# Equivariant graph convolution: node norm, edge gather, windowed scatter, gating, residual

A Trainium2 kernel in raw Bass, and a series of changes to it. Each change is traced through the code, then its result is given.

`setup` loads weights and edge tables and derives, for each window of three 128-edge tiles, the least `dst` (`base`), and over all windows the greatest width (`span`). `node_stage` normalises the nodes, writes a linear map of them to the DRAM `table`, and starts `acc` with the self term. In `edge_pass` `gpsimd` gathers source rows, the tensor engine makes edge weights, the vector engine forms messages and one-hots, and matmuls sum each window and apply a second linear map, whose result the vector engine adds into `acc`; counted semaphores order the engines within a block, and the end of each block orders one stage before the next. `further_passes` repeats the edge work with windows moved by 64 nodes when `span` is 64 or more. `finish_stage` transposes `acc`, applies the sigmoid gate and adds the residual.

## The inputs

The reference program's inputs, by name, type and shape:

~~~text
x: float32 [12500, 160]
src: int32 [200000]
dst: int32 [200000]
edge_attr_4: float32 [200000, 4]
edge_attr_64: float32 [200000, 64]
node_vec1: float32 [12500, 1]
L0_gnn_lin1_ws: float32 [64, 64]
L0_gnn_lin1_wv: float32 [32, 32]
L0_gnn_fc_w1: float32 [64, 64]
L0_gnn_fc_w2: float32 [64, 224]
L0_gnn_sc_ws: float32 [64, 96]
L0_gnn_sc_wv: float32 [32, 32]
L0_gnn_lin2_ws: float32 [96, 96]
L0_gnn_lin2_wv: float32 [128, 32]
~~~

## The kernel

This version passes the check below.

~~~python
import math
from contextlib import ExitStack
import concourse.bass as bass
from concourse import mybir
F32 = mybir.dt.float32
I32 = mybir.dt.int32
ALU = mybir.AluOpType
ACT = mybir.ActivationFunctionType
AX = mybir.AxisListType
P = 128
NODES, EDGES, FEAT = 12500, 200000, 160
NS, NV, HID, WNUM = 64, 32, 64, 224
VEC = 3 * NV
OUTS = 96
NODE_TILES = -(-NODES // P)
NODES_PAD = NODE_TILES * P
GROUP = 7
NODE_ITERS = NODE_TILES // (2 * GROUP)
assert NODE_ITERS * 2 * GROUP == NODE_TILES
TILES_W = 3
SLOTS = 64
STEP_TILES = 2 * TILES_W
PAIRS = STEP_TILES // 2
STEPS = -(-EDGES // (STEP_TILES * P))
STEPS += STEPS % 2
ITERS = STEPS // 2
TILES = (STEPS + 1) * STEP_TILES
WINDOWS = 2 * (STEPS + 1)
ACC_COLS = NODES_PAD + SLOTS
PASSES = -(-NODES // SLOTS)
M_C, M_A, M_B, M_D, M_F, MSG = 0, 96, 160, 224, 320, 416
W_AB, W_C, W_F, W_D = 0, 128, 160, 192
TURNED_AT = (0, 192, 96)
HALF = 160
BANK = 512
SC_S = 1.0 / math.sqrt(64.0)
SC_V = 1.0 / math.sqrt(32.0)
LIN2 = 0.25 / math.sqrt(HID)
LIN2_S = LIN2 / math.sqrt(96.0)
LIN2_V = LIN2 / math.sqrt(128.0)
def build(nc, x, a_t, src_t, dst_t, ea_t, es_t, lin1_ws, lin1_wv, fc_w1, fc_w2, sc_ws, sc_wv,
          lin2_ws, lin2_wv, y):
    table = nc.dram_tensor("h_table", (NODES_PAD, FEAT), F32, kind="Internal").ap()
    ctx = ExitStack()
    with ctx:
        def sb(name, shape, dt=F32):
            return ctx.enter_context(nc.sbuf_tensor(name, shape, dt))
        k = dict(
            ident=sb("ident", [P, P]), iota=sb("iota", [P, SLOTS]),
            wv=sb("wv", [P, 5, OUTS]), ws=sb("ws", [P, 3, OUTS]),
            fc1=sb("fc1", [P, P]), fc2=sb("fc2", [P, WNUM]),
            l1s=sb("l1s", [NS, NS]), l1v=sb("l1v", [VEC, VEC]),
            scs=sb("scs", [NS, OUTS]), scv=sb("scv", [VEC, OUTS]),
            a=sb("a", [P, NODE_TILES]),
            src=sb("src_sb", [P, TILES], I32), ea=sb("ea", [P, TILES, 4]),
            rel=sb("rel", [P, TILES]),
            base=sb("base", [1, 2 + WINDOWS], I32), span=sb("span", [1, 1], I32),
            acc=sb("acc", [OUTS, 2, ACC_COLS]),
        )
        setup(nc, k, a_t, src_t, dst_t, ea_t, lin1_ws, lin1_wv, fc_w1, fc_w2, sc_ws, sc_wv,
              lin2_ws, lin2_wv)
        node_stage(nc, k, x, table)
        with ExitStack() as inner:
            bufs = edge_buffers(nc, inner)
            edge_pass(nc, k, bufs, table, es_t, "first")
            further_passes(nc, k, bufs, table, es_t)
        finish_stage(nc, k, x, y)
def setup(nc, k, a_t, src_t, dst_t, ea_t, lin1_ws, lin1_wv, fc_w1, fc_w2, sc_ws, sc_wv,
          lin2_ws, lin2_wv):
    chunks = [(c, min(P, WINDOWS - c)) for c in range(0, WINDOWS, P)]
    nch = len(chunks)
    with ExitStack() as ctx:
        def sb(name, shape, dt=F32):
            return ctx.enter_context(nc.sbuf_tensor(name, shape, dt))
        def sem(name):
            return ctx.enter_context(nc.semaphore(name))
        dst_i = sb("dst_i", [P, TILES], I32)
        least = sb("least", [P, WINDOWS])
        most = sb("most", [P, WINDOWS])
        ends = sb("ends", [P, 2, nch])
        width = sb("width", [P, 2])
        diag = sb("diag", [P, nch, P])
        base_all = sb("base_all", [P, WINDOWS])
        ones = sb("ones", [P, P])
        turned = [ctx.enter_context(nc.psum_tensor(f"turned{n}", [P, nch, P], F32)) for n in range(2)]
        spread = ctx.enter_context(nc.psum_tensor("spread", [P, 2 * BANK], F32))
        s_zero = sem("zeroed")
        s_ident = sem("ident_ready")
        s_w = sem("weights_in")
        s_dst = sem("dst_in")
        s_tab = sem("tables_in")
        s_ends = sem("window_ends_ready")
        s_turned = sem("ends_turned")
        s_diag = sem("diag_ready")
        s_spread = sem("bases_spread")
        s_width = sem("width_ready")
        s_wturned = sem("width_turned")
        s_chain = sem("vector_chain")
        block = ctx.enter_context(nc.Block())
        loads = []
        @block.sync
        def _(sp):
            sp.dma_start(dst_i[:, :], dst_t).then_inc(s_dst, 16)
            sp.wait_ge(s_zero, 4)
            wv, ws = k["wv"], k["ws"]
            to = [
                (k["fc1"][0:64, 0:64], fc_w1), (k["fc1"][64:128, 64:128], fc_w1),
                (k["fc2"][0:64, :], fc_w2), (k["fc2"][64:128, :], fc_w2),
                (k["l1s"][:, :], lin1_ws), (k["scs"][:, :], sc_ws),
                (ws[64:128, 0, :], lin2_ws[0:64, :]),
                (ws[32:64, 1, :], lin2_ws[64:96, :]), (ws[32:64, 2, :], lin2_ws[64:96, :]),
                (ws[64:96, 2, :], lin2_ws[64:96, :]),
            ]
            for c in range(3):
                d = slice(NV * c, NV * c + NV)
                to += [(k["l1v"][d, d], lin1_wv), (k["scv"][d, d], sc_wv)]
                to += [(wv[0:64, c, d], lin2_wv[0:64, :])]
                o1, o2 = [n for n in range(3) if n != c]
                to += [(wv[64:96, c, NV * o2:NV * o2 + NV], lin2_wv[96:128, :]),
                       (wv[96:128, c, NV * o1:NV * o1 + NV], lin2_wv[96:128, :])]
            to += [(wv[0:32, 3, 32:64], lin2_wv[64:96, :]), (wv[32:64, 3, 64:96], lin2_wv[64:96, :]),
                   (wv[64:96, 4, 0:32], lin2_wv[64:96, :])]
            for dst, of in to:
                sp.dma_start(dst, of).then_inc(s_w, 16)
            loads.append(len(to))
            sp.wait_ge(s_tab, 48)
        @block.scalar
        def _(act):
            act.dma_start(k["src"][:, :], src_t).then_inc(s_tab, 16)
            act.dma_start(k["ea"][:, :, :], ea_t).then_inc(s_tab, 16)
            act.dma_start(k["a"][:, :], a_t).then_inc(s_tab, 16)
        @block.gpsimd
        def _(pool):
            pool.memset(k["ident"][:, :], 0.0).then_inc(s_ident, 1)
            pool.wait_ge(s_ident, 1)
            pool.affine_select(out=k["ident"][:, :], in_=k["ident"][:, :], compare_op=ALU.not_equal,
                               fill=1.0, base=0, pattern=[[-1, P]], channel_multiplier=1)\
                .then_inc(s_ident, 1)
            pool.iota(k["iota"][:, :], pattern=[[1, SLOTS]], base=0, channel_multiplier=0,
                      allow_small_or_imprecise_dtypes=True).then_inc(s_ident, 1)
            pool.memset(ones[:, :], 1.0).then_inc(s_ident, 1)
            pool.memset(k["acc"][:, :, NODES_PAD:ACC_COLS], 0.0).then_inc(s_ident, 1)
        @block.vector
        def _(dve):
            for t in ("wv", "ws"):
                dve.memset(k[t][:, :, :], 0.0).then_inc(s_zero, 1)
            dve.memset(k["fc1"][:, :], 0.0).then_inc(s_zero, 1)
            dve.memset(k["l1v"][:, :], 0.0)
            dve.memset(k["scv"][:, :], 0.0).then_inc(s_zero, 1)
            dve.memset(ends[:, :, :], 0.0).then_inc(s_chain, 1)
            dve.wait_ge(s_dst, 16)
            dve.tensor_copy(k["rel"][:, :], dst_i[:, :]).then_inc(s_chain, 1)
            dve.wait_ge(s_chain, 2)
            by_window = k["rel"][:, :].rearrange("p (w t) -> p w t", t=TILES_W)
            dve.tensor_reduce(least[:, :], by_window, axis=AX.X, op=ALU.min).then_inc(s_ends, 1)
            dve.tensor_reduce(most[:, :], by_window, axis=AX.X, op=ALU.max).then_inc(s_ends, 1)
            dve.wait_ge(s_turned, 2)
            for n, op in ((0, ALU.min), (1, ALU.max)):
                for j, (_, m) in enumerate(chunks):
                    dve.tensor_reduce(ends[0:m, n, j:j + 1], turned[n][0:m, j, :], axis=AX.X, op=op)\
                       .then_inc(s_chain, 1)
            dve.wait_ge(s_chain, 2 + 2 * nch)
            dve.wait_ge(s_ident, 3)
            for j in range(nch):
                last = dve.tensor_scalar(diag[:, j, :], k["ident"][:, :], ends[:, 0, j:j + 1], None, ALU.mult)
                last.then_inc(s_diag, 1)
            dve.tensor_sub(ends[:, 1, :], ends[:, 1, :], ends[:, 0, :]).then_inc(s_chain, 1)
            dve.wait_ge(s_chain, 3 + 2 * nch)
            dve.tensor_reduce(width[:, 0:1], ends[:, 1, :], axis=AX.X, op=ALU.max).then_inc(s_width, 1)
            dve.wait_ge(s_spread, 1)
            dve.tensor_copy(base_all[:, :], spread[:, 0:WINDOWS]).then_inc(s_chain, 1)
            dve.memset(k["base"][:, 0:2], NODES_PAD)
            dve.wait_ge(s_chain, 4 + 2 * nch)
            dve.tensor_copy(k["base"][:, 2:2 + WINDOWS], base_all[0:1, :])
            dve.tensor_tensor(by_window, by_window,
                              base_all[:, :].unsqueeze(2).broadcast_to([P, WINDOWS, TILES_W]),
                              ALU.subtract)
            dve.wait_ge(s_wturned, 1)
            dve.tensor_reduce(width[0:1, 1:2], spread[0:1, 2 * BANK - P:2 * BANK], axis=AX.X, op=ALU.max)\
               .then_inc(s_chain, 1)
            dve.wait_ge(s_chain, 5 + 2 * nch)
            dve.tensor_copy(k["span"][:, :], width[0:1, 1:2])
            dve.wait_ge(s_w, 16 * loads[0])
            dve.tensor_scalar_mul(k["l1s"][:, :], k["l1s"][:, :], SC_S)
            dve.tensor_scalar_mul(k["l1v"][:, :], k["l1v"][:, :], SC_V)
            dve.tensor_scalar_mul(k["scs"][:, :], k["scs"][:, :], SC_S)
            dve.tensor_scalar_mul(k["scv"][:, :], k["scv"][:, :], SC_V)
            wv, ws = k["wv"], k["ws"]
            dve.tensor_scalar_mul(ws[:, :, :], ws[:, :, :], LIN2_S).then_inc(s_chain, 1)
            dve.tensor_scalar_mul(wv[:, :, :], wv[:, :, :], LIN2_V).then_inc(s_chain, 1)
            dve.wait_ge(s_chain, 7 + 2 * nch)
            dve.tensor_scalar_mul(ws[32:64, 1:3, :], ws[32:64, 1:3, :], 1.0 / math.sqrt(3.0))
            dve.tensor_scalar_mul(ws[64:96, 2, :], ws[64:96, 2, :], 1.0 / math.sqrt(3.0))
            half = 1.0 / math.sqrt(2.0)
            for c in range(3):
                o1, o2 = [n for n in range(3) if n != c]
                for row, d, i in ((64, o1, o2), (96, o2, o1)):
                    w = wv[row:row + 32, c, NV * i:NV * i + NV]
                    plus = (d, c) == ((i + 1) % 3, (i + 2) % 3)
                    dve.tensor_scalar_mul(w, w, half if plus else -half)
        @block.tensor
        def _(pe):
            pe.wait_ge(s_ident, 2)
            for n, ends_of in enumerate((least, most)):
                pe.wait_ge(s_ends, n + 1)
                for j, (c, m) in enumerate(chunks):
                    last = pe.transpose(turned[n][0:m, j, :], ends_of[:, c:c + m], k["ident"][:, :])
                last.then_inc(s_turned, 1)
            pe.wait_ge(s_ident, 4)
            pe.wait_ge(s_diag, nch)
            for j, (c, m) in enumerate(chunks):
                last = pe.matmul(spread[:, c:c + m], ones[:, :], diag[:, j, 0:m], start=True, stop=True)
            last.then_inc(s_spread, 1)
            pe.wait_ge(s_width, 1)
            pe.wait_ge(s_chain, 4 + 2 * nch)
            pe.transpose(spread[0:1, 2 * BANK - P:2 * BANK], width[:, 0:1], k["ident"][:, :])\
              .then_inc(s_wturned, 1)
def node_stage(nc, k, x, table):
    TURN = 2 * GROUP
    x_v = x.rearrange("(t p) f -> p t f", p=P)
    table_v = table.rearrange("(t p) f -> p t f", p=P)
    with ExitStack() as ctx:
        def sb(name, shape, dt=F32):
            return ctx.enter_context(nc.sbuf_tensor(name, shape, dt))
        def sem(name):
            return ctx.enter_context(nc.semaphore(name))
        def pb(name):
            return ctx.enter_context(nc.psum_tensor(name, [P, BANK], F32))
        xin = sb("xin", [P, TURN, FEAT])
        stats = sb("stats", [P, TURN, 6])
        mv = sb("mv", [P, TURN, 2])
        std = sb("std", [P, TURN])
        rstd = sb("rstd", [P, TURN])
        shift = sb("shift", [P, TURN])
        h = sb("h", [P, TURN, FEAT])
        hts = sb("hts", [NS, 2, P])
        htv = sb("htv", [VEC, 2, P])
        rows = sb("rows", [P, TURN, FEAT])
        ps_t = [pb(f"node_turned{n}") for n in range(2)]
        ps_r = [pb(f"node_rows{n}") for n in range(2)]
        ps_s = [pb(f"node_self{n}") for n in range(2)]
        x_in = [sem(f"x_in{g}") for g in range(2)]
        stats_ok = sem("stats_ready")
        stats_seen = sem("stats_seen")
        mv_ok = sem("mean_var_ready")
        var_ok = sem("var_ready")
        std_ok = sem("std_ready")
        rstd_ok = sem("rstd_ready")
        shift_ok = sem("shift_ready")
        h_ok = sem("h_ready")
        turned = sem("h_turned")
        ht_ok = sem("hT_ready")
        lin_ok = sem("linear1_done")
        rows_ok = sem("rows_ready")
        self_ok = sem("self_kept")
        out_done = [sem(f"rows_out{g}") for g in range(2)]
        block = ctx.enter_context(nc.Block())
        def load(sp, turn, g):
            sp.dma_start(xin[:, g * GROUP:(g + 1) * GROUP, :],
                         x_v[:, bass.ds(turn * TURN + g * GROUP, GROUP), :]).then_inc(x_in[g], 16)
        @block.sync
        def _(sp):
            for g in range(2):
                load(sp, 0, g)
            with sp.Fori(0, NODE_ITERS - 1) as i:
                for g in range(2):
                    sp.wait_ge(h_ok, i * TURN + (g + 1) * GROUP)
                    load(sp, i + 1, g)
        @block.gpsimd
        def _(pool):
            with pool.Fori(0, NODE_ITERS) as i:
                for g in range(2):
                    pool.wait_ge(rows_ok, i * TURN + (g + 1) * GROUP)
                    pool.dma_start(table_v[:, bass.ds(i * TURN + g * GROUP, GROUP), :],
                                   rows[:, g * GROUP:(g + 1) * GROUP, :]).then_inc(out_done[g], 16)
            for g in range(2):
                pool.wait_ge(out_done[g], 16 * NODE_ITERS)
        @block.vector
        def _(dve):
            with dve.Fori(0, NODE_ITERS) as i:
                for g in range(2):
                    grp = slice(g * GROUP, (g + 1) * GROUP)
                    dve.wait_ge(x_in[g], 16 * i + 16)
                    for t in range(g * GROUP, (g + 1) * GROUP):
                        dve.bn_stats(stats[:, t, :], xin[:, t, :]).then_inc(stats_ok, 1)
                    dve.wait_ge(stats_ok, i * TURN + (g + 1) * GROUP)
                    dve.sem_inc(stats_seen, 1)
                    for t in range(g * GROUP, (g + 1) * GROUP):
                        dve.bn_aggr(mv[:, t, :], stats[:, t, :]).then_inc(mv_ok, 1)
                    dve.wait_ge(mv_ok, i * TURN + (g + 1) * GROUP)
                    dve.tensor_scalar_add(std[:, grp], mv[:, grp, 1], 1e-5).then_inc(var_ok, 1)
                for g in range(2):
                    grp = slice(g * GROUP, (g + 1) * GROUP)
                    dve.wait_ge(std_ok, 2 * i + g + 1)
                    dve.reciprocal(rstd[:, grp], std[:, grp]).then_inc(rstd_ok, 1)
                    dve.wait_ge(rstd_ok, 2 * i + g + 1)
                    dve.scalar_tensor_tensor(out=shift[:, grp], in0=mv[:, grp, 0], scalar=-1.0,
                                             in1=rstd[:, grp], op0=ALU.mult, op1=ALU.mult)\
                       .then_inc(shift_ok, 1)
                def row(t):
                    dve.wait_ge(lin_ok, i * TURN + t + 1)
                    dve.tensor_scalar(rows[:, t, :], ps_r[t % 2][:, 0:FEAT],
                                      k["a"][:, bass.ds(i * TURN + t, 1)], None, ALU.mult)\
                       .then_inc(rows_ok, 1)
                for t in range(TURN):
                    dve.wait_ge(turned, i * TURN + t + 1)
                    dve.tensor_copy(hts[:, t % 2, :], ps_t[t % 2][0:NS, 0:P])
                    dve.tensor_copy(htv[:, t % 2, :], ps_t[t % 2][0:VEC, P:2 * P]).then_inc(ht_ok, 1)
                    if t:
                        row(t - 1)
                row(TURN - 1)
                dve.wait_ge(out_done[0], 16 * i + 16)
                dve.wait_ge(out_done[1], 16 * i + 16)
        @block.scalar
        def _(act):
            with act.Fori(0, NODE_ITERS) as i:
                for g in range(2):
                    grp = slice(g * GROUP, (g + 1) * GROUP)
                    act.wait_ge(var_ok, 2 * i + g + 1)
                    act.activation(std[:, grp], std[:, grp], ACT.Sqrt).then_inc(std_ok, 1)
                def keep(t):
                    act.wait_ge(lin_ok, i * TURN + t + 1)
                    act.activation(k["acc"][:, :, bass.ds((i * TURN + t) * P, P)],
                                   ps_s[t % 2][0:OUTS, 0:2 * P].rearrange("p (a n) -> p a n", a=2),
                                   ACT.Copy).then_inc(self_ok, 1)
                for t in range(TURN):
                    if t % GROUP == 0:
                        act.wait_ge(shift_ok, 2 * i + t // GROUP + 1)
                    act.activation(h[:, t, :], xin[:, t, :], ACT.Relu, bias=shift[:, t:t + 1],
                                   scale=rstd[:, t:t + 1]).then_inc(h_ok, 1)
                    if t >= 2:
                        keep(t - 2)
                keep(TURN - 2)
                keep(TURN - 1)
        @block.tensor
        def _(pe):
            with pe.Fori(0, NODE_ITERS) as i:
                def turn(t):
                    pe.wait_ge(h_ok, i * TURN + t + 1)
                    pe.transpose(ps_t[t % 2][0:VEC, P:2 * P], h[:, t, NS:FEAT], k["ident"][:, :])
                    pe.transpose(ps_t[t % 2][0:NS, 0:P], h[:, t, 0:NS], k["ident"][:, :])\
                      .then_inc(turned, 1)
                turn(0)
                for t in range(TURN):
                    if t + 1 < TURN:
                        turn(t + 1)
                    pe.wait_ge(ht_ok, i * TURN + t + 1)
                    if t >= 2:
                        pe.wait_ge(rows_ok, i * TURN + t - 1)
                        pe.wait_ge(self_ok, i * TURN + t - 1)
                    hs, hv = hts[:, t % 2, :], htv[:, t % 2, :]
                    pe.matmul(ps_r[t % 2][:, 0:NS], hs, k["l1s"][:, :], start=True, stop=True)
                    pe.matmul(ps_r[t % 2][:, NS:FEAT], hv, k["l1v"][:, :], start=True, stop=True)
                    pe.matmul(ps_s[t % 2][0:OUTS, 0:P], k["scv"][:, :], hv, start=True, stop=True)
                    pe.matmul(ps_s[t % 2][0:OUTS, P:2 * P], k["scs"][:, :], hs, start=True, stop=True)\
                      .then_inc(lin_ok, 1)
                pe.wait_ge(rows_ok, i * TURN + TURN)
                pe.wait_ge(self_ok, i * TURN + TURN)
def edge_buffers(nc, ctx):
    def sb(name, shape, dt=F32):
        return ctx.enter_context(nc.sbuf_tensor(name, shape, dt))
    def pb(name, banks=1):
        return ctx.enter_context(nc.psum_tensor(name, [P, banks * BANK], F32))
    def sem(name):
        return ctx.enter_context(nc.semaphore(name))
    return dict(
        idx=sb("idx", [P, 2, STEP_TILES], I32),
        rows=sb("gathered", [P, 2, STEP_TILES, FEAT]),
        est=sb("edge_scalars", [P, 2, PAIRS * P]),
        hid=sb("hidden", [P, 2, PAIRS * P]),
        hot=sb("onehot", [P, STEP_TILES, SLOTS]),
        s=sb("weighted_onehot", [P, 2, STEP_TILES, 4, SLOTS]),
        msg=sb("messages", [P, 2, 2, MSG]),
        sums=sb("sums", [P, 2, 2 * HALF]),
        turned=sb("sums_turned", [P, 2, 3, P]),
        zeros=sb("zeros", [P, 3 * P]),
        w_ps=pb("weights_ps", 4), sum_ps=[pb("sums_ps_a"), pb("sums_ps_b")],
        ht_ps=pb("hidden_or_turned_ps"), out_ps=pb("out_ps"),
        zeroed=sem("zeros_ready"), primed=sem("pipeline_primed"),
        est_in=[sem(f"edge_scalars_in{u}") for u in range(2)],
        idx_ok=sem("indices_ready"), gathers_begun=sem("gathers_begun"),
        rows_in=[sem(f"rows_gathered{u}") for u in range(2)],
        hid_mm=sem("hidden_product_done"), hid_ok=sem("hidden_ready"),
        w_mm=sem("weights_done"),
        hot_ok=sem("onehot_ready"), s_ok=sem("weighted_onehot_ready"),
        msg_ok=sem("messages_ready"),
        sum_mm=sem("window_summed"), sum_ok=sem("sums_copied"),
        turn_mm=sem("sums_turned_ps"), turn_ok=sem("sums_turned_copied"),
        out_mm=sem("linear2_done"), out_added=sem("window_added"),
    )
EDGE_SEMS = ("zeroed", "primed", "est_in", "idx_ok", "gathers_begun", "rows_in", "hid_mm", "hid_ok", "w_mm", "hot_ok",
             "s_ok", "msg_ok", "sum_mm", "sum_ok", "turn_mm", "turn_ok", "out_mm", "out_added")
def edge_pass(nc, k, b, table, es_t, name):
    with ExitStack() as ctx:
        block = ctx.enter_context(nc.Block(name=f"edges_{name}"))
        def load_scalars(sp, step, u):
            sp.dma_start(b["est"][:, u, :], es_t[bass.ds(step, 1), :, :].rearrange("s p e -> p (s e)"))\
              .then_inc(b["est_in"][u], 16)
        @block.sync
        def _(sp):
            for u in range(2):
                load_scalars(sp, u, u)
            with sp.Fori(0, ITERS - 1) as i:
                for u in range(2):
                    sp.wait_ge(b["hid_mm"], 2 * i + u + 1)
                    load_scalars(sp, 2 * i + 2 + u, u)
            sp.wait_ge(b["hid_mm"], STEPS - 1)
            load_scalars(sp, STEPS, 0)
            sp.wait_ge(b["est_in"][0], 16 * (ITERS + 1))
        @block.gpsimd
        def _(pool):
            pool.memset(b["zeros"][:, :], 0.0).then_inc(b["zeroed"], 1)
            def gather(step, u, nth):
                pool.tensor_copy(b["idx"][:, u, :], k["src"][:, bass.ds(step * STEP_TILES, STEP_TILES)])\
                    .then_inc(b["idx_ok"], 1)
                pool.wait_ge(b["idx_ok"], nth)
                pool.sem_inc(b["gathers_begun"], 1)
                for t in range(STEP_TILES):
                    pool.indirect_dma_start(
                        b["rows"][:, u, t, :], None, table[:, :],
                        bass.IndirectOffsetOnAxis(ap=b["idx"][:, u, t:t + 1], axis=0))\
                        .then_inc(b["rows_in"][u], 16)
            for u in range(2):
                gather(u, u, u + 1)
            with pool.Fori(0, ITERS - 1) as i:
                for u in range(2):
                    pool.wait_ge(b["msg_ok"], (2 * i + u) * PAIRS + PAIRS)
                    gather(2 * i + 2 + u, u, 2 * i + u + 3)
        @block.scalar
        def _(act):
            def hidden(u, n):
                act.wait_ge(b["hid_mm"], n)
                act.activation(b["hid"][:, u, :], b["ht_ps"][:, 0:PAIRS * P], ACT.Silu,
                               scale=1.0 / math.sqrt(64.0)).then_inc(b["hid_ok"], 1)
            def copy_sums(half, window):
                act.wait_ge(b["sum_mm"], window + 1)
                act.activation(b["sums"][:, half, :], b["sum_ps"][half][:, 0:2 * HALF], ACT.Copy)\
                   .then_inc(b["sum_ok"], 1)
            def copy_turned(half, flush):
                act.wait_ge(b["turn_mm"], flush)
                act.activation(b["turned"][:, half, :, :],
                               b["ht_ps"][:, 0:3 * P].rearrange("p (a n) -> p a n", a=3), ACT.Copy)\
                   .then_inc(b["turn_ok"], 1)
            act.wait_ge(b["zeroed"], 1)
            act.activation(b["turned"][:, 0, :, :],
                           b["zeros"][:, :].rearrange("p (a n) -> p a n", a=3), ACT.Copy)\
               .then_inc(b["primed"], 1)
            act.activation(b["sums"][:, 1, :], b["zeros"][:, 0:2 * HALF], ACT.Copy)\
               .then_inc(b["sum_ok"], 1)
            hidden(0, 1)
            with act.Fori(0, ITERS) as i:
                for u in range(2):
                    step = 2 * i + u
                    copy_turned(1, 2 * step + 1)
                    hidden(1 - u, step + 2)
                    copy_sums(0, 2 * step)
                    copy_turned(0, 2 * step + 2)
                    copy_sums(1, 2 * step + 1)
            copy_turned(1, 2 * STEPS + 1)
        @block.vector
        def _(dve):
            def onehots(step, u, nth):
                dve.tensor_tensor(
                    b["hot"][:, :, :],
                    k["iota"][:, :].unsqueeze(1).broadcast_to([P, STEP_TILES, SLOTS]),
                    k["rel"][:, bass.ds(step * STEP_TILES, STEP_TILES)].unsqueeze(2)
                    .broadcast_to([P, STEP_TILES, SLOTS]), ALU.is_equal).then_inc(b["hot_ok"], 1)
                dve.wait_ge(b["hot_ok"], nth)
                dve.tensor_tensor(
                    b["s"][:, u, :, :, :],
                    b["hot"][:, :, :].unsqueeze(2).broadcast_to([P, STEP_TILES, 4, SLOTS]),
                    k["ea"][:, bass.ds(step * STEP_TILES, STEP_TILES), :].unsqueeze(3)
                    .broadcast_to([P, STEP_TILES, 4, SLOTS]), ALU.mult).then_inc(b["s_ok"], 1)
            def messages(u, p, slot, pair):
                dve.wait_ge(b["w_mm"], pair + 1)
                m = b["msg"][:, slot, :, :]
                w = b["w_ps"][:, 2 * slot * BANK:(2 * slot + 2) * BANK].rearrange("p (t c) -> p t c", t=2)
                g = b["rows"][:, u, 2 * p:2 * p + 2, :]
                dve.tensor_tensor(
                    m[:, :, M_A:M_A + 2 * NS].rearrange("p t (k c) -> p t k c", k=2),
                    w[:, :, W_AB:W_AB + 2 * NS].rearrange("p t (k c) -> p t k c", k=2),
                    g[:, :, 0:NS].unsqueeze(2).broadcast_to([P, 2, 2, NS]), ALU.mult)
                for at, of in ((M_C, W_C), (M_D, W_D), (M_F, W_F)):
                    last = dve.tensor_tensor(
                        m[:, :, at:at + VEC].rearrange("p t (k c) -> p t k c", k=3),
                        w[:, :, of:of + NV].unsqueeze(2).broadcast_to([P, 2, 3, NV]),
                        g[:, :, NS:FEAT].rearrange("p t (k c) -> p t k c", k=3), ALU.mult)
                last.then_inc(b["msg_ok"], 1)
            def add(flush, base):
                dve.wait_ge(b["out_mm"], flush + 1)
                a = k["acc"][:, :, bass.ds(base, SLOTS)]
                dve.tensor_tensor(a, a, b["out_ps"][0:OUTS, 0:2 * SLOTS].rearrange("p (a n) -> p a n", a=2),
                                  ALU.add).then_inc(b["out_added"], 1)
            def bases(first, n):
                return nc.values_load_multi_w_load_instructions(
                    k["base"][0:1, bass.ds(first, n)], engines=(mybir.EngineType.DVE,), min_val=0,
                    max_val=NODES_PAD, skip_runtime_bounds_check_because="least dst, or the pad")[1]
            onehots(0, 0, 1)
            with dve.Fori(0, ITERS) as i:
                at = bases(4 * i, 4)
                for u in range(2):
                    step = 2 * i + u
                    dve.wait_ge(b["rows_in"][u], (i + 1) * 16 * STEP_TILES)
                    messages(u, 0, (PAIRS * u) % 2, PAIRS * step)
                    add(2 * step, at[2 * u])
                    messages(u, 1, (PAIRS * u + 1) % 2, PAIRS * step + 1)
                    dve.wait_ge(b["s_ok"], step + 1)
                    onehots(step + 1, 1 - u, step + 2)
                    messages(u, 2, (PAIRS * u + 2) % 2, PAIRS * step + 2)
                    add(2 * step + 1, at[2 * u + 1])
            at = bases(2 * STEPS, 2)
            add(2 * STEPS, at[0])
            add(2 * STEPS + 1, at[1])
        @block.tensor
        def _(pe):
            def hidden(u, nth):
                pe.wait_ge(b["est_in"][u], 16 * nth)
                pe.matmul(b["ht_ps"][:, 0:PAIRS * P], k["fc1"][:, :], b["est"][:, u, :],
                          start=True, stop=True).then_inc(b["hid_mm"], 1)
            def weights(u, p, slot):
                for t in range(2):
                    half = slice(64 * t, 64 * t + 64)
                    last = pe.matmul(b["w_ps"][:, (2 * slot + t) * BANK:(2 * slot + t) * BANK + WNUM],
                                     b["hid"][half, u, p * P:(p + 1) * P], k["fc2"][half, :],
                                     start=True, stop=True)
                last.then_inc(b["w_mm"], 1)
            def sum_tile(u, t, slot):
                first, end = t % TILES_W == 0, t % TILES_W == TILES_W - 1
                ps = b["sum_ps"][t // TILES_W]
                m = b["msg"][:, slot, t % 2, :]
                s0, sx, sy, sz = (b["s"][:, u, t, c, :] for c in range(4))
                dxz_fy = m[:, M_D:M_D + 6 * NV].rearrange("p (k c) -> p k c", c=2 * NV)[:, :, 0:NV]
                lo, hi = ps[0:64, :], ps[64:128, :]
                for out, lhs, rhs, start, stop in (
                    (lo[:, HALF:2 * HALF], s0, m[:, M_C:M_C + HALF], first, end),
                    (hi[:, HALF + NV:2 * HALF], sz, m[:, M_B:M_B + P], first, end),
                    (lo[:, 0:NS], sx, m[:, M_B:M_B + NS], False, end),
                    (hi[:, 0:NS], sy, m[:, M_B:M_B + NS], False, end),
                    (lo[:, NS:HALF], sx, m[:, M_D + NV:M_D + 4 * NV], False, end),
                    (hi[:, NS:HALF], sy, dxz_fy, False, end),
                    (hi[:, HALF:HALF + NV], sz, m[:, M_F + 2 * NV:MSG], False, end),
                ):
                    last = pe.matmul(out, lhs, rhs, start=start, stop=stop, skip_group_check=True)
                return last
            def turn(half):
                sums = b["sums"][:, half, :]
                for n, c in enumerate(TURNED_AT):
                    last = pe.transpose(b["ht_ps"][:, n * P:(n + 1) * P], sums[:, c:c + P], k["ident"][:, :])
                last.then_inc(b["turn_mm"], 1)
            def linear2(half):
                t = b["turned"][:, half, :, :]
                lo, hi = slice(0, SLOTS), slice(SLOTS, P)
                wv, ws = k["wv"], k["ws"]
                vec = [(wv[:, 0, :], t[:, 0, lo]), (wv[:, 1, :], t[:, 0, hi]), (wv[:, 3, :], t[:, 1, lo]),
                       (wv[:, 2, :], t[:, 1, hi]), (wv[:, 4, :], t[:, 2, lo])]
                sca = [(ws[:, 0, :], t[:, 1, lo]), (ws[:, 1, :], t[:, 2, lo]), (ws[:, 2, :], t[:, 2, hi])]
                for n, (w, r) in enumerate(vec):
                    pe.matmul(b["out_ps"][0:OUTS, lo], w, r, start=n == 0, stop=n == len(vec) - 1)
                for n, (w, r) in enumerate(sca):
                    last = pe.matmul(b["out_ps"][0:OUTS, hi], w, r, start=n == 0, stop=n == len(sca) - 1)
                last.then_inc(b["out_mm"], 1)
            hidden(0, 1)
            pe.wait_ge(b["primed"], 1)
            linear2(0)
            pe.wait_ge(b["hid_ok"], 1)
            weights(0, 0, 0)
            weights(0, 1, 1)
            pe.wait_ge(b["s_ok"], 1)
            with pe.Fori(0, ITERS) as i:
                for u in range(2):
                    step = 2 * i + u
                    even = (PAIRS * u) % 2
                    pe.wait_ge(b["msg_ok"], PAIRS * step + 1)
                    sum_tile(u, 0, even)
                    pe.wait_ge(b["sum_ok"], 2 * step + 1)
                    turn(1)
                    sum_tile(u, 1, even)
                    weights(u, 2, even)
                    pe.wait_ge(b["turn_ok"], 2 * step + 1)
                    hidden(1 - u, i + 1 + u)
                    pe.wait_ge(b["msg_ok"], PAIRS * step + 2)
                    sum_tile(u, 2, 1 - even).then_inc(b["sum_mm"], 1)
                    pe.wait_ge(b["out_added"], 2 * step + 1)
                    linear2(1)
                    sum_tile(u, 3, 1 - even)
                    pe.wait_ge(b["hid_ok"], step + 2)
                    weights(1 - u, 0, 1 - even)
                    pe.wait_ge(b["sum_ok"], 2 * step + 2)
                    turn(0)
                    pe.wait_ge(b["msg_ok"], PAIRS * step + 3)
                    sum_tile(u, 4, even)
                    sum_tile(u, 5, even).then_inc(b["sum_mm"], 1)
                    weights(1 - u, 1, even)
                    pe.wait_ge(b["turn_ok"], 2 * step + 2)
                    pe.wait_ge(b["out_added"], 2 * step + 2)
                    linear2(0)
            pe.wait_ge(b["sum_ok"], 2 * STEPS + 1)
            turn(1)
            pe.wait_ge(b["turn_ok"], 2 * STEPS + 1)
            pe.wait_ge(b["out_added"], 2 * STEPS + 1)
            linear2(1)
def further_passes(nc, k, b, table, es_t):
    widest = nc.values_load(k["span"][0:1, 0:1], min_val=0, max_val=NODES - 1,
                            skip_runtime_bounds_check_because="a difference of two dst")
    with nc.If(widest >= SLOTS):
        with nc.Fori(1, PASSES) as n:
            with nc.If(widest >= n * SLOTS):
                with ExitStack() as ctx:
                    block = ctx.enter_context(nc.Block(name="move_windows"))
                    @block.vector
                    def _(dve):
                        dve.tensor_scalar_add(k["rel"][:, :], k["rel"][:, :], -float(SLOTS))
                        dve.tensor_scalar(k["base"][:, :], k["base"][:, :], float(SLOTS), float(NODES_PAD),
                                          ALU.add, ALU.min)
                    @block.gpsimd
                    def _(pool):
                        for name in EDGE_SEMS:
                            sems = b[name] if isinstance(b[name], list) else [b[name]]
                            for s in sems:
                                pool.sem_clear(s)
                edge_pass(nc, k, b, table, es_t, "further")
def finish_stage(nc, k, x, y):
    TURN = 2 * GROUP
    x_v = x.rearrange("(t p) f -> p t f", p=P)
    y_v = y.rearrange("(t p) f -> p t f", p=P)
    with ExitStack() as ctx:
        def sb(name, shape, dt=F32):
            return ctx.enter_context(nc.sbuf_tensor(name, shape, dt))
        def sem(name):
            return ctx.enter_context(nc.semaphore(name))
        xin = sb("x_again", [P, TURN, FEAT])
        part = sb("acc_part", [OUTS, 2, 2, P])
        sig = sb("sigmoid", [P, 2, OUTS])
        gated = sb("gated", [P, 2, FEAT])
        out = sb("out_rows", [P, TURN, FEAT])
        ps = [ctx.enter_context(nc.psum_tensor(f"pre_ps{n}", [P, BANK], F32)) for n in range(2)]
        x_in = [sem(f"x_again_in{g}") for g in range(2)]
        part_ok = sem("part_ready")
        pre_ok = sem("pre_ready")
        sig_ok = sem("sigmoid_ready")
        gated_ok = sem("gated_ready")
        rows_ok = sem("out_rows_ready")
        out_done = [sem(f"out_done{g}") for g in range(2)]
        block = ctx.enter_context(nc.Block())
        def load(sp, turn, g):
            sp.dma_start(xin[:, g * GROUP:(g + 1) * GROUP, :],
                         x_v[:, bass.ds(turn * TURN + g * GROUP, GROUP), :]).then_inc(x_in[g], 16)
        @block.sync
        def _(sp):
            for g in range(2):
                load(sp, 0, g)
            with sp.Fori(0, NODE_ITERS - 1) as i:
                for g in range(2):
                    sp.wait_ge(rows_ok, i * TURN + (g + 1) * GROUP)
                    load(sp, i + 1, g)
        @block.gpsimd
        def _(pool):
            with pool.Fori(0, NODE_ITERS) as i:
                for g in range(2):
                    pool.wait_ge(rows_ok, i * TURN + (g + 1) * GROUP)
                    pool.dma_start(y_v[:, bass.ds(i * TURN + g * GROUP, GROUP), :],
                                   out[:, g * GROUP:(g + 1) * GROUP, :]).then_inc(out_done[g], 16)
            for g in range(2):
                pool.wait_ge(out_done[g], 16 * NODE_ITERS)
        @block.scalar
        def _(act):
            with act.Fori(0, NODE_ITERS) as i:
                def part_of(t):
                    act.activation(part[:, t % 2, :, :], k["acc"][:, :, bass.ds((i * TURN + t) * P, P)],
                                   ACT.Copy).then_inc(part_ok, 1)
                part_of(0)
                for t in range(TURN):
                    if t + 1 < TURN:
                        if t >= 1:
                            act.wait_ge(pre_ok, i * TURN + t)
                        part_of(t + 1)
                    act.wait_ge(pre_ok, i * TURN + t + 1)
                    if t >= 2:
                        act.wait_ge(gated_ok, i * TURN + t - 1)
                    act.activation(sig[:, t % 2, :], ps[t % 2][:, OUTS:2 * OUTS], ACT.Sigmoid,
                                   scale=k["a"][:, bass.ds(i * TURN + t, 1)]).then_inc(sig_ok, 1)
                act.wait_ge(gated_ok, i * TURN + TURN)
        @block.tensor
        def _(pe):
            with pe.Fori(0, NODE_ITERS) as i:
                for t in range(TURN):
                    pe.wait_ge(part_ok, i * TURN + t + 1)
                    if t >= 2:
                        pe.wait_ge(gated_ok, i * TURN + t - 1)
                    for n in range(2):
                        last = pe.transpose(ps[t % 2][:, n * OUTS:(n + 1) * OUTS], part[:, t % 2, n, :],
                                            k["ident"][0:OUTS, 0:OUTS])
                    last.then_inc(pre_ok, 1)
                pe.wait_ge(gated_ok, i * TURN + TURN)
        @block.vector
        def _(dve):
            with dve.Fori(0, NODE_ITERS) as i:
                for t in range(TURN):
                    if t % GROUP == 0:
                        dve.wait_ge(x_in[t // GROUP], 16 * i + 16)
                    a = k["a"][:, bass.ds(i * TURN + t, 1)]
                    dve.wait_ge(sig_ok, i * TURN + t + 1)
                    dve.scalar_tensor_tensor(out=gated[:, t % 2, 0:NS], in0=ps[t % 2][:, OUTS:OUTS + NS],
                                             scalar=a, in1=sig[:, t % 2, 0:NS], op0=ALU.mult, op1=ALU.mult)
                    dve.scalar_tensor_tensor(
                        out=gated[:, t % 2, NS:FEAT].rearrange("p (i c) -> p i c", i=3),
                        in0=ps[t % 2][:, 0:VEC].rearrange("p (i c) -> p i c", i=3), scalar=a,
                        in1=sig[:, t % 2, NS:OUTS].unsqueeze(1).broadcast_to([P, 3, NV]),
                        op0=ALU.mult, op1=ALU.mult).then_inc(gated_ok, 1)
                    dve.wait_ge(gated_ok, i * TURN + t + 1)
                    dve.tensor_add(out[:, t, :], gated[:, t % 2, :], xin[:, t, :]).then_inc(rows_ok, 1)
                dve.wait_ge(out_done[0], 16 * i + 16)
                dve.wait_ge(out_done[1], 16 * i + 16)
def kernel(x, src, dst, edge_attr_4, edge_attr_64, node_vec1, L0_gnn_lin1_ws, L0_gnn_lin1_wv,
           L0_gnn_fc_w1, L0_gnn_fc_w2, L0_gnn_sc_ws, L0_gnn_sc_wv, L0_gnn_lin2_ws, L0_gnn_lin2_wv):
    import numpy as np
    import concourse.bacc as bacc
    from concourse.bass_utils import run_bass_kernel_spmd
    x = np.asarray(x)
    nodes = np.zeros((NODES_PAD, FEAT), np.float32)
    nodes[:NODES, :NS] = x[:, :NS]
    nodes[:NODES, NS:] = x[:, NS:].reshape(NODES, NV, 3).transpose(0, 2, 1).reshape(NODES, VEC)
    attr = np.zeros((NODES_PAD,), np.float32)
    attr[:NODES] = np.asarray(node_vec1)[:, 0]
    more = TILES * P - EDGES
    tiled = lambda v: np.ascontiguousarray(v.reshape(TILES, P).T)
    scalars = np.zeros((STEPS + 1, PAIRS, 2, P, NS), np.float32)
    scalars.reshape(-1, NS)[:EDGES] = np.asarray(edge_attr_64)
    ea = np.pad(np.asarray(edge_attr_4), ((0, more), (0, 0)))
    arrays = dict(
        x=nodes, node_attr=np.ascontiguousarray(attr.reshape(NODE_TILES, P).T),
        src=tiled(np.pad(np.asarray(src), (0, more))),
        dst=tiled(np.pad(np.asarray(dst), (0, more), mode="edge")),
        edge_attr=np.ascontiguousarray(ea.reshape(TILES, P, 4).transpose(1, 0, 2)),
        edge_scalars=np.ascontiguousarray(scalars.transpose(0, 2, 4, 1, 3).reshape(STEPS + 1, P, PAIRS * P)),
        lin1_ws=L0_gnn_lin1_ws, lin1_wv=L0_gnn_lin1_wv, fc_w1=L0_gnn_fc_w1, fc_w2=L0_gnn_fc_w2,
        sc_ws=L0_gnn_sc_ws, sc_wv=L0_gnn_sc_wv, lin2_ws=L0_gnn_lin2_ws, lin2_wv=L0_gnn_lin2_wv)
    arrays = {f"in_{n}": np.ascontiguousarray(v) for n, v in arrays.items()}
    nc = bacc.Bacc("TRN2", target_bir_lowering=False, num_devices=1)
    args = [nc.dram_tensor(n, v.shape, mybir.dt.from_np(v.dtype), kind="ExternalInput").ap()
            for n, v in arrays.items()]
    args.append(nc.dram_tensor("y", (NODES_PAD, FEAT), F32, kind="ExternalOutput").ap())
    build(nc, *args)
    got = np.asarray(run_bass_kernel_spmd(nc, [arrays], core_ids=[0]).results[0]["y"])[:NODES]
    out = np.empty((NODES, FEAT), np.float32)
    out[:, :NS] = got[:, :NS]
    out[:, NS:] = got[:, NS:].reshape(NODES, 3, NV).transpose(0, 2, 1).reshape(NODES, VEC)
    return out
~~~

## The check

Each version is built for the chip and then run in the instruction-level simulator with its race detector on. The run must end, and the outputs must be finite and agree with the reference within bounds. A version can fail by a data race (a PSUM bank conflict among them), a semaphore race, a deadlock, NaN or inf, wrong values, a read of memory that it has not written, or a refusal by the build. The simulator fills memory that was never written with NaN and refuses most reads of bytes that still belong to an earlier tile.

## Change 1, to the kernel above

~~~diff
--- before.py
+++ after.py
@@ -426,6 +426,8 @@
                 for u in range(2):
                     pool.wait_ge(b["msg_ok"], (2 * i + u) * PAIRS + PAIRS)
                     gather(2 * i + 2 + u, u, 2 * i + u + 3)
+            for u in range(2):
+                pool.wait_ge(b["rows_in"][u], ITERS * 16 * STEP_TILES)
         @block.scalar
         def _(act):
             def hidden(u, n):
@@ -600,20 +602,25 @@
             pe.wait_ge(b["out_added"], 2 * STEPS + 1)
             linear2(1)
 def further_passes(nc, k, b, table, es_t):
-    widest = nc.values_load(k["span"][0:1, 0:1], min_val=0, max_val=NODES - 1,
-                            skip_runtime_bounds_check_because="a difference of two dst")
-    with nc.If(widest >= SLOTS):
-        with nc.Fori(1, PASSES) as n:
-            with nc.If(widest >= n * SLOTS):
+    def widest():
+        return nc.values_load(k["span"][0:1, 0:1], min_val=0, max_val=NODES - 1,
+                              skip_runtime_bounds_check_because="a difference of two dst")
+    with nc.If(widest() >= SLOTS):
+        with nc.Fori(1, PASSES):
+            with nc.If(widest() >= SLOTS):
+                nc.all_engine_barrier()
                 with ExitStack() as ctx:
                     block = ctx.enter_context(nc.Block(name="move_windows"))
                     @block.vector
                     def _(dve):
                         dve.tensor_scalar_add(k["rel"][:, :], k["rel"][:, :], -float(SLOTS))
+                        dve.tensor_scalar_add(k["span"][:, :], k["span"][:, :], -float(SLOTS))
                         dve.tensor_scalar(k["base"][:, :], k["base"][:, :], float(SLOTS), float(NODES_PAD),
                                           ALU.add, ALU.min)
                     @block.gpsimd
                     def _(pool):
+                        for s in b["rows_in"]:
+                            pool.dma_reset(range(s.num, s.num + 1))
                         for name in EDGE_SEMS:
                             sems = b[name] if isinstance(b[name], list) else [b[name]]
                             for s in sems:
@@ -717,6 +724,10 @@
     import concourse.bacc as bacc
     from concourse.bass_utils import run_bass_kernel_spmd
     x = np.asarray(x)
+    order = np.arange(EDGES)
+    order[1500*128:1501*128], order[1507*128:1508*128] = order[1507*128:1508*128].copy(), order[1500*128:1501*128].copy()
+    order[1200*128:1201*128], order[1204*128:1205*128] = order[1204*128:1205*128].copy(), order[1200*128:1201*128].copy()
+    src, dst, edge_attr_4, edge_attr_64 = (np.asarray(v)[order] for v in (src, dst, edge_attr_4, edge_attr_64))
     nodes = np.zeros((NODES_PAD, FEAT), np.float32)
     nodes[:NODES, :NS] = x[:, :NS]
     nodes[:NODES, NS:] = x[:, NS:].reshape(NODES, NV, 3).transpose(0, 2, 1).reshape(NODES, VEC)
~~~

The host permutes edge tiles, `widest()` reloads a `span` that shrinks by `SLOTS` per pass, and a barrier, final `rows_in` waits and `dma_reset` calls are added. Two things are to be checked: whether every engine's load of `span` precedes the vector engine's decrement and follows the previous one, and whether all gathers counted by `rows_in` are complete, and known so to `gpsimd`, before `dma_reset` and `sem_clear`.

Every engine reads `span` in `widest()`, once for the outer test and once per trip of `nc.Fori(1, PASSES)`. `nc.all_engine_barrier()` stands between the inner test and `move_windows`, so all loads precede the vector engine's subtraction of 64. The next load follows the ends of the `move_windows` and further `edge_pass` blocks; block ends already order engines, since `sync` starts `finish_stage` with loads into memory that the edge buffers have freed and waits for no reader of them. At 16 edges per node the window of tiles 1506 to 1508, now holding tile 1500, spans about 72 nodes. One pass runs, `span` falls below 64, and all engines skip the other 194 trips alike.

Each `rows_in` semaphore receives 131 × 6 × 16 = 12576 increments. `gpsimd` waits for `ITERS * 16 * STEP_TILES`, also 12576, and a full count means that the data has landed. The same stream then runs `dma_reset` before `sem_clear`, so the DMA bookkeeping and the semaphore start the further pass from zero together. The remaining `EDGE_SEMS` are idle there, because every engine has left `edge_pass` and met the barrier.

Verdict: it passes the check.

Result: the version passed the check.

## Change 2, on top of change 1

~~~diff
--- before.py
+++ after.py
@@ -426,8 +426,6 @@
                 for u in range(2):
                     pool.wait_ge(b["msg_ok"], (2 * i + u) * PAIRS + PAIRS)
                     gather(2 * i + 2 + u, u, 2 * i + u + 3)
-            for u in range(2):
-                pool.wait_ge(b["rows_in"][u], ITERS * 16 * STEP_TILES)
         @block.scalar
         def _(act):
             def hidden(u, n):
~~~

The two waits of `gpsimd` on `rows_in` at the end of its part of `edge_pass` are removed, and the permuted edges, barrier and `dma_reset` calls stay. Two things are to be checked: whether the vector engine's waits on `rows_in` cover every gather issued, and whether the completion of those gathers is ordered before the `dma_reset` and `sem_clear` that `gpsimd` issues in `move_windows`.

`gather` is called for two priming steps and 2 × 130 loop steps, 262 in all, which gives 131 steps to each of the two `rows_in` semaphores. Six gathers of 16 per step make 12576. The vector engine waits for `(i + 1) * 16 * STEP_TILES` on both semaphores in every trip, and at `i` = 130 that is 12576. Since the full count means that the data has landed, no gather is left outstanding.

The last wait of `gpsimd` for another engine is on `msg_ok` at 780 of the 786 increments, and that wait does not prove that the last two steps are complete. The vector engine has that proof before it leaves `edge_pass`. It must then reach `nc.all_engine_barrier()`, and `gpsimd` passes the barrier only after it. `dma_reset` and `sem_clear` stand inside `move_windows`, behind the barrier. They follow all completions, with the DMA bookkeeping reset before the semaphore is zeroed. The barrier also keeps every load of `span` ahead of its decrement, so the single pass for the roughly 72-node window starts cleanly.

Verdict: it passes the check.

Result: the version passed the check.

## Change 3, on top of change 1

~~~diff
--- before.py
+++ after.py
@@ -608,7 +608,6 @@
     with nc.If(widest() >= SLOTS):
         with nc.Fori(1, PASSES):
             with nc.If(widest() >= SLOTS):
-                nc.all_engine_barrier()
                 with ExitStack() as ctx:
                     block = ctx.enter_context(nc.Block(name="move_windows"))
                     @block.vector
~~~

The `nc.all_engine_barrier()` between the inner `nc.If(widest() >= SLOTS)` and the `move_windows` block is removed. Two things are to be checked: whether every engine's read of `span` in `widest()` is ordered before the vector engine's write of `span`, and whether each engine's last use of the `EDGE_SEMS` semaphores in the preceding `edge_pass` is ordered before `gpsimd` clears them.

Every engine loads `span` in the outer `widest()` and again in the inner one, both after the end of the first `edge_pass` block, which is the last point that orders the engines. At 16 edges per node the window of tiles 1506 to 1508, now holding tile 1500, spans about 72 nodes, so both tests are true and `move_windows` is entered. The scalar engine has no part in that block. The vector engine goes from its own load to the `rel` update and then writes `span`. No semaphore or barrier lies between the scalar engine's inner load and this write, so the write is a race with that read. The engines are independent processors (the Trainium skill, "Trainium Architecture — The Big Picture"): a late scalar load may see the value less 64 and skip a pass that the others enter.

The `EDGE_SEMS` are last used inside the preceding `edge_pass`, whose end precedes the clears, and next used after `move_windows` ends. That place holds, but the unordered write of `span` comes first and fails the version.

Verdict: it fails with a data race.

Result: the version failed with a data race.

~~~text
RaceCondition: Single-core race (core 0)
WRITE(span) without proper synchronization with prior op READ(span) which is Activation_sequencer instruction #2830, but this WRITE is only synchronized with Activation_sequencer instructions through #2824.
Prior Instruction I-1536 : ACT TensorLoad out=[R[Activation_tmp_load_span_1534]] in=[dt.int32@span_set:[[1, 1], [1, 1]]] 
Current Instruction I-1545 : DVE TensorScalarPtr out=[dt.int32@span_set:[[1, 1], [1, 1]]] in=[dt.int32@span_set:[[1, 1], [1, 1]], -64] op0=AluOpType.add reverse0=False op1=AluOpType.bypass reverse1=False apply_transpose=False is_tensor_scalar_addr=False is_scalar_tensor_tensor=False is_tensor_tensor_scan=False negate_second_output=False 
~~~

## Change 4, to the kernel above

~~~diff
--- before.py
+++ after.py
@@ -614,6 +614,8 @@
                                           ALU.add, ALU.min)
                     @block.gpsimd
                     def _(pool):
+                        for s in b["rows_in"]:
+                            pool.dma_reset(range(s.num, s.num + 1))
                         for name in EDGE_SEMS:
                             sems = b[name] if isinstance(b[name], list) else [b[name]]
                             for s in sems:
@@ -717,6 +719,10 @@
     import concourse.bacc as bacc
     from concourse.bass_utils import run_bass_kernel_spmd
     x = np.asarray(x)
+    order = np.arange(EDGES)
+    order[1500*128:1501*128], order[1507*128:1508*128] = order[1507*128:1508*128].copy(), order[1500*128:1501*128].copy()
+    order[1200*128:1201*128], order[1204*128:1205*128] = order[1204*128:1205*128].copy(), order[1200*128:1201*128].copy()
+    src, dst, edge_attr_4, edge_attr_64 = (np.asarray(v)[order] for v in (src, dst, edge_attr_4, edge_attr_64))
     nodes = np.zeros((NODES_PAD, FEAT), np.float32)
     nodes[:NODES, :NS] = x[:, :NS]
     nodes[:NODES, NS:] = x[:, NS:].reshape(NODES, NV, 3).transpose(0, 2, 1).reshape(NODES, VEC)
~~~

The host permutes edge tiles and `gpsimd` calls `dma_reset` on each `rows_in` semaphore before the clears, with `widest` still loaded once and `edge_pass` unchanged. Two things are to be checked: whether every gather counted by `rows_in` is complete, and ordered before `gpsimd`, when `dma_reset` and `sem_clear` run, and whether the `widest` value each engine holds stays valid through every `nc.If(widest >= n * SLOTS)`.

Each `rows_in` semaphore gets 131 × 6 × 16 = 12576 increments. `gpsimd` last waits for another engine on `msg_ok`, at 780 of 786, and that wait does not see the final gathers. The vector engine does: at `i` = 130 it waits for `(i + 1) * 16 * STEP_TILES` = 12576 on both semaphores. The end of the `edge_pass` block then orders `gpsimd` after it, as block ends must, since `sync` starts `finish_stage` with loads into memory that the edge buffers have freed and waits for no reader of them. `dma_reset` and then `sem_clear` follow in one stream, so the gathers' bookkeeping and the counts both restart at zero.

`widest` is loaded by each engine once, after the first pass, and no line here writes `span` afterwards. At 16 edges per node the window of tiles 1506 to 1508, now holding tile 1500, spans about 72 nodes. Every engine therefore finds `widest >= n * SLOTS` true for `n` = 1 and false from 128 on. One further pass runs, with `rel` lowered and `base` raised by 64, and it reaches the slots beyond 63.

Verdict: it passes the check.

Result: the version passed the check.
